# A change to a kernel

A Trainium2 kernel in raw Bass. Each change is traced through the code before it is run; then its result is given, and at the end why.

## The inputs

The reference program's inputs, by name, type and shape:

~~~text
L0_attn_x: float32 [16, 512, 128]
L0_attn_sf_w: float32 [128, 128]
L0_attn_sf_b: float32 [128]
L0_attn_mask: float32 [128, 128]
L0_attn_wq: float32 [128, 128]
L0_attn_bq: float32 [128]
L0_attn_wk: float32 [128, 128]
L0_attn_bk: float32 [128]
L0_attn_wv: float32 [128, 128]
L0_attn_bv: float32 [128]
L0_attn_wo: float32 [128, 128]
L0_attn_bo: float32 [128]
L0_attn_ff1_w: float32 [512, 128]
L0_attn_ff1_b: float32 [512]
L0_attn_ff2_w: float32 [128, 512]
L0_attn_ff2_b: float32 [128]
L0_attn_g1: float32 [128]
L0_attn_b1: float32 [128]
L0_attn_g2: float32 [128]
L0_attn_b2: float32 [128]
L0_attn_g3: float32 [128]
L0_attn_b3: float32 [128]
L0_ffn_wg: float32 [32, 128]
L0_ffn_w1: float32 [32, 128, 128]
L0_ffn_w2: float32 [32, 128, 128]
L0_ffn_w3: float32 [32, 128, 128]
L0_ffn_sw1: float32 [128, 128]
L0_ffn_sw2: float32 [128, 128]
L0_ffn_sw3: float32 [128, 128]
~~~

## The kernel

This version passes the check below. Parts that the changes do not touch are left out, as marked.

~~~python
from contextlib import ExitStack
import concourse.bass as bass
from concourse import mybir
FP32 = mybir.dt.float32
BF16 = mybir.dt.bfloat16
I32 = mybir.dt.int32
U32 = mybir.dt.uint32
ALU = mybir.AluOpType
ACT = mybir.ActivationFunctionType
AX = mybir.AxisListType.X
P = 128
NB, SEQ, D = 16, 512, 128
TILES = SEQ // P
NH, DH = 16, 8
FFC = 4
NE, TOPK, GROUPS, TOPG = 32, 4, 8, 4
GE = NE // GROUPS
NTOK = NB * SEQ
CAP = int(1.25 * NTOK * TOPK / NE)
CT = CAP // P
W_AT, ID_AT, SUM_AT = D, D + NE, D + NE + 1
ROW = D + NE + 2
SLOTS = 20
PARTS_Q = (0, 1, 2, 0, 1, 0)
PARTS_K = (0, 0, 0, 1, 1, 2)
NS = len(PARTS_Q)
SIDES, NH2, DEPTH_S = 2, NH // 2, 8
DIAGONAL, WIDE, REST = (0, 2), (1, 3), 4
LN_EPS, SUM_EPS = 1e-5, 1e-9
PE_AT = {"t1": -18, "sf": -15, "t2": -10, "q": -9, "k": -7, "v": -5, "pv": (5, 6, 7, 7), "by_token": 9, "ct": 27, "wo": 29, "t3": 35, "ff1": (36, 37, 37, 38), "ff2": (41, 41, 42, 42), "t4": 48, "logits": 52, "counts": 66}
ACT_AT = {"n1T": -18, "n2T": -10, "q_out": -9, "k_out": -7, "q_part2": -7, "k_part2": -6, "save": 6, "ctT": 28, "n3T": 35, "h1": (36, 37, 37, 38), "x2T": 48, "exp": 55}
DVE_AT = {"stats0": -23, "aggr0": -22, "norm0": -19, "x1": -15, "stats1": -14, "aggr1": -13, "norm1": -11, "v_out": -3, "den": 9, "rden": 10, "ctx": 11, "xm": 29, "stats2": 31, "aggr2": 32, "norm2": 34, "xf": 42, "stats3": 43, "aggr3": 45, "norm3": 47, "lg": 52, "group_max": 53, "group_top": 54, "group_four": 55, "group_mark": 56, "group_left": 57, "masked": 58, "top": 59, "top_four": 60, "top_mark": 61, "sel": 62, "weight_sum": 63, "row": 64, "pos": 67, "carry": 68, "slots8": 68, "idx": 69}
POOL_AT = {"xsf": -21, "rstd0": -22, "rstd1": -12, "x1b": -8, "xfb": -8, "q_less1": -8, "k_less1": -6, "q_less2": -6, "k_less2": -5, "rstd2": 32, "xs": 31, "rstd3": 46, "row": 69, "scatter": (73, 74, 74, 75, 77, 77, 78, 78, 78, 79, 80, 81, 82, 83, 84, 85)}
TAKEN_MARK = float(2 ** 22)
OUT_OF_REACH = 3e38
class Batch:
    def __init__(self, r, k, copies=2):
        self.r, self.k, self.copies = r, k, copies
        self.n = copies * r + k
        self.par = k % copies
        self.half = r + k // copies
    def shift(self, by):
        return Batch(self.r, self.k + by, self.copies)
    def live(self):
        return not isinstance(self.n, int) or 0 <= self.n < NB
def after(engine, semaphore, value):
    if isinstance(value, int) and value <= 0:
        return
    engine.wait_ge(semaphore, value)
def due(b, slot, at):
    sequence = b.shift(-(at // SLOTS))
    return sequence if at % SLOTS == slot and sequence.live() else None
def done_before(sequence, at, other):
    count = sequence.n - (other - at) // SLOTS
    return min(count, NB) if isinstance(count, int) else count
def run_sequences(iteration):
    for b in range(-2, NB + 4):
        iteration(Batch(0, b))
def build(nc, x, sfT, maskT, wqT, wkT, wvT, woT, ff1T, ff2T, sf_b, bq, bk, bv, bo, ff1_b, ff2_b,
          g1, b1, g2, b2, g3, b3, wgT, w1, w2, w3, sw1, sw2, sw3, out):
    x_v = x.rearrange("b (t p) d -> b p t d", p=P)
    out_v = out.rearrange("b (t p) d -> b p t d", p=P)
    slots = nc.dram_tensor("slots", [NE * NTOK, ROW], FP32, kind="Internal").ap()
    slots_v = slots.rearrange("(e n p) r -> e p n r", e=NE, p=P)[:, :, 0:CT, :]
    x2 = nc.dram_tensor("x2", [NTOK, D], FP32, kind="Internal").ap()
    x2_v = x2.rearrange("(b t p) d -> b p t d", p=P, t=TILES)
    y4 = nc.dram_tensor("y4", [(NTOK + CAP) * TOPK + NE, D], FP32, kind="Internal").ap()
    y4_v = y4[0:NTOK * TOPK, :].rearrange("(b t p k) d -> b p t k d", p=P, t=TILES, k=TOPK)
    y4_half = y4[0:NTOK * TOPK, :].rearrange("(h p c) d -> h p c d", p=P, c=TILES * TOPK // 2)
    xT = nc.dram_tensor("xT", [NB, D, SEQ], FP32, kind="Internal").ap()
    with ExitStack() as ctx:
        place = ctx
        def sb(name, shape, dt=FP32):
            return place.enter_context(nc.sbuf_tensor(name, shape, dt))
        def pair(name, shape, dt=FP32):
            return [sb(f"{name}_{i}", shape, dt) for i in range(2)]
        def sem(name):
            return ctx.enter_context(nc.semaphore(name))
        SFT, MASKT, SFW = sb("SFT", [P, D]), sb("MASKT", [P, D]), sb("SFW", [P, D])
        WQ, WK, WV, WO = sb("WQ", [P, D]), sb("WK", [P, D]), sb("WV", [P, D]), sb("WO", [P, D])
        FF1, FF2 = sb("FF1", [P, FFC * P]), sb("FF2", [P, FFC, D])
        WG = sb("WG", [P, NE])
        SW1, SW2, SW3 = sb("SW1", [P, D]), sb("SW2", [P, D]), sb("SW3", [P, D])
        SFB, BV, BO, FF2B = sb("SFB", [P, D]), sb("BV", [P, D]), sb("BO", [P, D]), sb("FF2B", [P, D])
        BQ, BK, BQS = sb("BQ", [P, 1]), sb("BK", [P, 1]), sb("BQS", [P, 1])
        G1, B1, G2, B2 = sb("G1", [P, 1]), sb("B1", [P, 1]), sb("G2", [P, 1]), sb("B2", [P, 1])
        G3, B3, FF1B = sb("G3", [P, 1]), sb("B3", [P, 1]), sb("FF1B", [P, FFC])
        IDENT = sb("IDENT", [P, P])
        CAUSAL = sb("CAUSAL", [P, 2 * P])
        EARLIER, ALLONE = sb("EARLIER", [P, P], BF16), sb("ALLONE", [P, P], BF16)
        NEGHALF, EPS, ZERO, STEP = (sb(n, [P, TILES]) for n in ("NEGHALF", "EPS", "ZERO", "STEP"))
        IOTA_I = sb("IOTA_I", [P, NE], I32)
        IOTA_E = sb("IOTA_E", [P, NE])
        TOK_I, TOK = sb("TOK_I", [P, CT], I32), sb("TOK", [P, CT])
        FILL = sb("FILL", [P, CT, ROW])
        TICK, WARM = sb("TICK", [P, 1]), sb("WARM", [P, TILES])
# ... lines 97 to 100 left out
        XM = sb("XM", [P, TILES, D])
        XS = sb("XS", [P, TILES, D])
        NORM_C, NORM_D = sb("NORM_C", [P, TILES, D]), sb("NORM_D", [P, TILES, D])
        NORM = [NORM_C, NORM_C, NORM_D]
        NORMT_C, NORMT_D = sb("NORMT_C", [P, SEQ]), sb("NORMT_D", [P, SEQ])
        NORMT = [NORMT_C, NORMT_C, NORMT_D]
        STATS = [sb(f"STATS{i}", [P, TILES, 6]) for i in range(4)]
        MV = [sb(f"MV{i}", [P, TILES, 2]) for i in range(4)]
        VE = [sb(f"VE{i}", [P, TILES]) for i in range(4)]
        RSTD = [sb(f"RSTD{i}", [P, TILES]) for i in range(4)]
        QF, KF = sb("QF", [P, SEQ]), sb("KF", [P, SEQ])
        QP = [sb(f"QP{i}", [P, SEQ], BF16) for i in range(3)]
        KP = [sb(f"KP{i}", [P, SEQ], BF16) for i in range(3)]
        QS, KS = pair("QS", [P, NH2, SEQ], BF16), pair("KS", [P, NH2, SEQ], BF16)
        VONE = pair("VONE", [P, TILES, NH, DH + 1])
        ATT = pair("ATT", [P, 4, TILES * SEQ])
        OSB = sb("OSB", [P, SEQ])
        DEN, RDEN = sb("DEN", [P, TILES, 4]), sb("RDEN", [P, TILES, 4])
        CTX, CTXT = sb("CTX", [P, TILES, D]), sb("CTXT", [P, SEQ])
        H1 = sb("H1", [P, FFC, SEQ])
        ROWS = pair("ROWS", [P, TILES, ROW])
        X2T = sb("X2T", [P, SEQ])
        LG, ML = sb("LG", [P, TILES, NE]), sb("ML", [P, TILES, NE])
        GM, GM8 = sb("GM", [P, TILES, GROUPS]), sb("GM8", [P, TILES, 8])
        GR, KG = sb("GR", [P, TILES, GROUPS]), sb("KG", [P, TILES, GROUPS])
        RMAX, NRMAX = sb("RMAX", [P, TILES]), sb("NRMAX", [P, TILES])
        M8 = sb("M8", [P, TILES, 8])
        MR = sb("MR", [P, TILES, NE])
        SEL = sb("SEL", [P, TILES + 1, NE], BF16)
        EXWM, ZW = sb("EXWM", [P, 2, TILES, NE]), sb("ZW", [P, 2, TILES])
        EX, WM = EXWM[:, 0, :, :], EXWM[:, 1, :, :]
        PB = sb("PB", [P, TILES, NE])
        CARRY = sb("CARRY", [P, NE])
        D8 = sb("D8", [P, TILES, 8])
        IDX = pair("IDX", [P, TILES, TOPK], I32)
        SC = ctx.enter_context(nc.psum_tensor("SC", [P, 4, 512], FP32))
        O = ctx.enter_context(nc.psum_tensor("O", [P, 512], FP32))
        LA = ctx.enter_context(nc.psum_tensor("LA", [P, 512], FP32))
        LB = ctx.enter_context(nc.psum_tensor("LB", [P, 512], FP32))
        LC = ctx.enter_context(nc.psum_tensor("LC", [P, 512], FP32))
# ... lines 141 to 148 left out
        setup_pool, setup_dve, setup_act = sem("setup_pool"), sem("setup_dve"), sem("setup_act")
# ... lines 150 to 161 left out
        def att_head(hg, side, h):
            return ATT[hg % 2][:, SIDES * side + h, :]
        def att_diagonal(hg, side, h):
            return att_head(hg, side, h).rearrange("p (k q) -> p k q", k=TILES)[:, :, 0:P]
        def att_wide(hg, h):
            return ATT[hg % 2][:, h::2, 2 * P:8 * P].rearrange("p s (k q) -> p s k q", k=2)[:, :, :, 0:2 * P]
        def att_rest(hg):
            return ATT[hg % 2][:, :, :].rearrange("p s (k q) -> p (s k) q", k=2)[:, :, P:2 * P]
# ... lines 170 to 178 left out
        def by_side(dst, src):
            return [(dst[SIDES * 32 * i:SIDES * 32 * (i + 1), :],
                     src.rearrange("(d h i) o -> i d h o", d=DH, i=SIDES)[i]) for i in range(SIDES)]
# ... lines 182 to 188 left out
                   (SW3[:, :], sw3)]
        FIRST_IN, QKV_IN = 16 * len(first_sp + first_act), 16 * len(qkv_sp + qkv_act)
        REST_IN = 16 * len(rest_sp)
        SETUP_POOL, SETUP_DVE = 16, 7
        BANDS = ((0, TILES), (TILES, 2 * TILES), (2 * TILES, CT))
        STACKED = 16 * 2 * NS
        SENT = 16 * TILES * TOPK
        seq_block = seq_scope.enter_context(nc.Block())
        @seq_block.sync
        def _(sp):
            sp.dma_start(X[0][:, :, :], x_v[0]).then_inc(x_in[0], 16)
            for dst, src in first_sp:
                sp.dma_start(dst, src, allow_slow_non_contiguous=True).then_inc(first_in, 16)
            for dst, src in qkv_sp:
                sp.dma_start(dst, src, allow_slow_non_contiguous=True).then_inc(qkv_in, 16)
            for dst, src in rest_sp:
                sp.dma_start(dst, src, allow_slow_non_contiguous=True).then_inc(rest_in, 16)
            def iteration(b):
                c, e, nxt = b.shift(1), b.shift(-2), b.shift(2)
                if nxt.live() and not (isinstance(nxt.n, int) and nxt.n == 0):
                    after(sp, x_used, nxt.n - 1)
                    sp.dma_start(X[nxt.par][:, :, :], x_v[bass.ds(nxt.n, 1)].rearrange("o p t d -> (o p) t d")
                                 ).then_inc(x_in[nxt.par], 16)
                if e.live():
                    sp.wait_ge(x2_ready, e.n + 1)
                    sp.dma_start(x2_v[bass.ds(e.n, 1)].rearrange("o p t d -> (o p) t d"),
                                 ROWS[e.par][:, :, 0:D]).then_inc(x2_stored[e.par], 16)
                    sp.wait_ge(x2T_ready, e.n + 1)
                    sp.dma_start(xT[bass.ds(e.n, 1)].rearrange("o d t -> (o d) t"), X2T[:, :]).then_inc(xT_saved, 16)
                if c.live():
                    after(sp, sc_ready, SLOTS * (c.n - 1))
                    if c.n < 2:
                        sp.wait_ge(stacks_zeroed, 2 * (c.n + 1))
                    for part in range(3):
                        for stack, parts, order, ready in (
                                (QS, QP, PARTS_Q, (q01_ready, q2_ready, q3_ready)),
                                (KS, KP, PARTS_K, (k01_ready, k2_ready, k3_ready))):
                            sp.wait_ge(ready[part], c.n + 1)
                            for at in range(NS):
                                if order[at] == part:
                                    sp.dma_start(
                                        stack[c.par][at:P:DEPTH_S, :, :],
                                        parts[part][:, :].rearrange_multi_partition(
                                            "(g h) t -> g h t", g=SIDES * DH).to_physical()
                                    ).then_inc(stack_in[c.par], 16)
            run_sequences(iteration)
        @seq_block.gpsimd
        def _(pool):
            nc.gpsimd.memset(IDENT[:, :], 0.0).then_inc(setup_pool, 1)
            nc.gpsimd.memset(CAUSAL[:, :], 1.0).then_inc(setup_pool, 1)
            nc.gpsimd.memset(EARLIER[:, :], 1.0).then_inc(setup_pool, 1)
            nc.gpsimd.memset(NEGHALF[:, :], -0.5).then_inc(setup_pool, 1)
            nc.gpsimd.memset(EPS[:, :], LN_EPS).then_inc(setup_pool, 1)
            nc.gpsimd.memset(ZERO[:, :], 0.0).then_inc(setup_pool, 1)
            nc.gpsimd.memset(STEP[:, :], float(TOPK * SEQ)).then_inc(setup_pool, 1)
            nc.gpsimd.iota(IOTA_I[:, :], pattern=[[1, NE]], base=0, channel_multiplier=0).then_inc(setup_pool, 1)
            nc.gpsimd.iota(TOK_I[:, :], pattern=[[TOPK * P, CT]], base=0, channel_multiplier=TOPK).then_inc(setup_pool, 1)
            pool.wait_ge(setup_pool, 9)
            nc.gpsimd.affine_select(out=IDENT[:, :], in_=IDENT[:, :], compare_op=ALU.not_equal, fill=1.0, base=0,
                                    pattern=[[-1, P]], channel_multiplier=1).then_inc(setup_pool, 1)
            causal2 = CAUSAL[:, :].rearrange("p (a q) -> p a q", a=2)
            nc.gpsimd.affine_select(out=causal2, in_=causal2, compare_op=ALU.is_ge, fill=0.0, base=0,
                                    pattern=[[0, 2], [1, P]], channel_multiplier=-1).then_inc(setup_pool, 1)
            nc.gpsimd.affine_select(out=EARLIER[:, :], in_=EARLIER[:, :], compare_op=ALU.is_ge, fill=0.0, base=0,
                                    pattern=[[1, P]], channel_multiplier=-1).then_inc(setup_pool, 1)
            nc.gpsimd.tensor_copy(IOTA_E[:, :], IOTA_I[:, :]).then_inc(setup_pool, 1)
            nc.gpsimd.tensor_copy(TOK[:, :], TOK_I[:, :]).then_inc(setup_pool, 1)
            pool.wait_ge(setup_pool, 14)
            nc.gpsimd.affine_select(out=EARLIER[:, :], in_=EARLIER[:, :], compare_op=ALU.not_equal, fill=TAKEN_MARK, base=0,
                                    pattern=[[-1, P]], channel_multiplier=1).then_inc(setup_pool, 1)
            nc.gpsimd.tensor_scalar(CARRY[:, :], IOTA_E[:, :], float(NTOK), None, ALU.mult).then_inc(setup_pool, 1)
            def rstd(i, b):
                pool.wait_ge(aggr_done[i], b.n + 1)
                nc.gpsimd.tensor_tensor(VE[i][:, :], MV[i][:, :, 1], EPS[:, :], ALU.add).then_inc(eps_added[i], 1)
                pool.wait_ge(eps_added[i], b.n + 1)
                nc.gpsimd.tensor_tensor(RSTD[i][:, :], VE[i][:, :], NEGHALF[:, :], ALU.pow
                                        ).then_inc(rstd_ready[i], 1)
            def row_bc(vec):
                return vec[:, :].unsqueeze(1).to_broadcast([P, TILES, D])
# ... lines 268 to 341 left out
        def _(dve):
# ... lines 343 to 345 left out
            def set_up(n, s):
                if (n, s) == (-2, 18):
                    dve.wait_ge(first_in, FIRST_IN)
                    nc.vector.tensor_tensor(SFW[:, :], SFT[:, :], MASKT[:, :], ALU.mult).then_inc(sfw_ready, 1)
                if (n, s) == (-1, 1):
                    dve.wait_ge(qkv_in, QKV_IN)
# ... lines 352 to 355 left out
                if (n, s) == (-1, 9):
                    nc.vector.memset(QS[1][:, :, :], 0.0).then_inc(stacks_zeroed, 1)
                    nc.vector.memset(KS[1][:, :, :], 0.0).then_inc(stacks_zeroed, 1)
                if (n, s) == (-1, 10):
                    nc.vector.memset(O[:, :], 0.0).then_inc(setup_dve, 1)
                    for i in range(2):
                        nc.vector.memset(VONE[i][:, :, :, DH:DH + 1], 1.0).then_inc(setup_dve, 1)
                    nc.vector.memset(ALLONE[:, :], 1.0).then_inc(setup_dve, 1)
                    nc.vector.memset(SEL[:, :, :], 0.0).then_inc(setup_dve, 1)
                    nc.vector.memset(FILL[:, :, :], 0.0).then_inc(stacks_zeroed, 1)
                if (n, s) == (-1, 18):
                    dve.wait_ge(stacks_zeroed, 5)
                    dve.wait_ge(setup_pool, SETUP_POOL)
                    nc.vector.memset(FILL[:, :, SUM_AT], 1.0).then_inc(setup_dve, 1)
                    nc.vector.tensor_scalar(FILL[:, :, ID_AT], TOK[:, :], float(TOPK * NTOK), None, ALU.add
                                            ).then_inc(setup_dve, 1)
            def stats(i, src):
                for t in range(TILES):
                    last = nc.vector.bn_stats(STATS[i][:, t, :], src[:, t, :])
                return last
            def aggregate(i):
                for t in range(TILES):
                    last = nc.vector.bn_aggr(MV[i][:, t, :], STATS[i][:, t, :])
                last.then_inc(aggr_done[i], 1)
            def normalise(i, dst, src, b):
                dve.wait_ge(rstd_ready[i], b.n + 1)
                for t in range(TILES):
                    last = nc.vector.tensor_scalar(dst[:, t, 0:D], src[:, t, :], MV[i][:, t, 0:1],
                                                   RSTD[i][:, t:t + 1], ALU.subtract, ALU.mult)
                return last
            def tiles(psum):
                return psum[:, :].rearrange("p (t d) -> p t d", t=TILES)
# ... lines 388 to 416 left out
            def iteration(b):
                for s in range(SLOTS):
# ... lines 419 to 441 left out
                        owed, last = owed or last is not None, None
                    if c := due(b, s, DVE_AT["v_out"]):
                        if c.n == 0:
                            dve.wait_ge(setup_dve, SETUP_DVE - 2)
                        dve.wait_ge(v_done, c.n + 1)
                        after(dve, pv_done, 4 * (c.n - 1))
                        nc.vector.tensor_tensor(
                            VONE[c.par][:, :, :, 0:DH], LA[:, :].rearrange("p (t h c) -> p t h c", t=TILES, h=NH),
                            BV[:, :].rearrange("p (h c) -> p h c", h=NH).unsqueeze(1).to_broadcast(
                                [P, TILES, NH, DH]), ALU.add).then_inc(v_ready, 1)
                        owed, last = owed or last is not None, None
                    for step, name in enumerate(("den", "rden", "ctx")):
# ... lines 454 to 598 left out
            def save_context(b, hg):
                act.wait_ge(pv_done, 4 * b.n + hg + 1)
                after(act, ot_done, 4 * b.n + hg)
                nc.scalar.copy(OSB[:, :], O[:, :]).then_inc(o_saved, 1)
# ... lines 603 to 685 left out
        def _(pe):
            pe.wait_ge(setup_pool, SETUP_POOL)
            LA_USERS = {"t1": (n1T_ready, 1, 1), "logits": (lg_ready, 1, 1), "sf": (x1_ready, 1, 1),
                        "t2": (n2T_ready, 1, 1), "q": (q01_ready, 1, 1), "k": (k01_ready, 1, 1),
                        "v": (v_ready, 1, 1), "counts": (pos_ready, 1, 1)}
            LB_USERS = {"ct": (ctT_ready, 1, 1), "wo": (xm_ready, 1, 1),
                        "t3": (n3T_ready, 1, 1), "ff2": (xf_ready, 1, 1)}
            LC_USERS = {"t4": (x2T_ready, 1, 1)}
# ... lines 694 to 696 left out
            def start_of(user):
                if user.startswith("by_token"):
                    return PE_AT["by_token"] + 5 * int(user[-1])
                at = PE_AT[user.split("_")[0]]
                return at[int(user[-1]) if user.startswith("ff1") else 0] if isinstance(at, tuple) else at
            def bank_read(users, user, sequence):
                start = start_of(user)
                others = sorted((name for name in users if name != user),
                                key=lambda name: (start - start_of(name)) % SLOTS)
                for name in others[:1] if not isinstance(sequence.n, int) else others:
                    semaphore, counts, which = users[name]
                    count = done_before(sequence, start, start_of(name))
                    if not isinstance(count, int) or count > 0:
                        pe.wait_ge(semaphore, counts * (count - 1) + which)
            def transposes(psum, src):
                for t in range(TILES):
                    last = nc.tensor.transpose(psum[:, t * P:(t + 1) * P], src(t), IDENT[:, :])
                return last
            def by_token(psum, srcT, weight, width):
                for t in range(TILES):
                    last = nc.tensor.matmul(psum[:, t * width:(t + 1) * width], srcT[:, t * P:(t + 1) * P],
                                            weight, start=True, stop=True)
                return last
# ... lines 720 to 731 left out
                def block(h, side, at, key, query, count):
                    rows = slice(P // SIDES * side, P // SIDES * (side + 1))
                    return nc.tensor.matmul(SC[:, bank + side, at:at + count * P],
                                            k[rows, 2 * hg + h, key * P:(key + 1) * P],
                                            q[rows, 2 * hg + h, query * P:(query + count) * P], start=True, stop=True)
# ... lines 737 to 764 left out
            def context_by_token(b, hg):
                pe.wait_ge(o_saved, 4 * b.n + hg + 1)
                bank_read(LC_USERS, f"by_token_{hg}", b)
                transposes(LC, lambda t: OSB[:, t * P:(t + 1) * P]).then_inc(ot_done, 1)
# ... lines 769 to 859 left out
        seq_scope.close()
        moe_scope = ExitStack()
        place = moe_scope
        DEEP, YDEEP = 4, 6
        def ring(name, shape, dt=FP32, n=DEEP):
            return [sb(f"{name}_{i}", shape, dt) for i in range(n)]
        W1, W2, W3 = ring("W1", [P, D]), ring("W2", [P, D]), ring("W3", [P, D])
        LIST, OUTB = ring("LIST", [P, CT, ROW]), ring("OUTB", [P, CT, D])
        TAKEN, RANK, IDS = ring("TAKEN", [P, CT, NE], FP32, 2), ring("RANK", [P, CT], FP32, 2), ring("IDS", [P, CT], I32)
        RSUM, WT = ring("RSUM", [P, CT], FP32, 2), ring("WT", [P, CT])
        XE, SH, HT = pair("XE", [P, SEQ]), pair("SH", [P, SEQ]), pair("HT", [P, SEQ])
        XSH, X2B = pair("XSH", [P, SEQ]), pair("X2B", [P, TILES, D])
        ZX = sb("ZX", [P, NB, TILES, D])
        Y4, RES = ring("Y4", [P, TILES, TOPK, D], FP32, YDEEP), ring("RES", [P, TILES, D], FP32, YDEEP)
        SUMS = 8
        FSTATS, FMV = ring("FSTATS", [P, TILES, 6], FP32, SUMS), ring("FMV", [P, TILES, 2], FP32, SUMS)
        FVE, FRSTD, FSHIFT = (ring(n, [P, TILES], FP32, SUMS) for n in ("FVE", "FRSTD", "FSHIFT"))
        list_in = [sem(f"list_in{i}") for i in range(DEEP)]
        shared_in = [sem("shared_in0"), sem("shared_in1")]
        scattered = [sem(f"scattered{i}") for i in range(DEEP)]
        (tr_done, xe_ready, h_done, silu_done, ht_ready, ffn_done, out_saved, taken_ready, rank_ready, ids_ready) = (
            sem(n) for n in ("tr_done", "xe_ready", "h_done", "silu_done", "ht_ready", "ffn_done", "out_saved",
                             "taken_ready", "rank_ready", "ids_ready"))
        rsum_ready, wt_ready = sem("rsum_ready"), sem("wt_ready")
        y_in = [sem(f"y_in{i}") for i in range(YDEEP)]
        out_stored = [sem(f"out_stored{i}") for i in range(YDEEP)]
        (high_ready, low_ready, four_ready, total_done, fstats_done, faggr_done, feps_added, frstd_ready, shift_ready, res_ready) = (
            sem(n) for n in ("high_ready", "low_ready", "four_ready", "total_done", "fstats_done", "faggr_done", "feps_added",
                             "frstd_ready", "shift_ready", "res_ready"))
        SHARED = -1
        CHUNKS = []
        for e in range(NE):
            CHUNKS += [(e, 0, 4), (e, 4, 4), (e, 8, 2), (SHARED, 2 * (e % 2), 2)]
        PER = len(CHUNKS) // NE
        NCH = len(CHUNKS)
        OWN = [k for k, ch in enumerate(CHUNKS) if ch[0] != SHARED]
        LISTED, SCATTERED = 16 * 4, 16 * CT
        T_BANK, H1_BANK = [SC[:, 0, :], SC[:, 1, :]], [SC[:, 2, :], SC[:, 3, :]]
        H3_BANK, OUT_BANK = [LA[:, :], LB[:, :]], [LC[:, :], O[:, :]]
        SUM_BANK = [*T_BANK, *H1_BANK, *H3_BANK, *OUT_BANK]
        block = moe_scope.enter_context(nc.Block())
        @block.sync
        def _(sp):
            for i in range(2):
                sp.wait_ge(rows_sent[i], SENT * NB // 2)
                sp.wait_ge(x2_stored[i], 16 * NB // 2)
            sp.wait_ge(xT_saved, 16 * NB)
            for e in range(NE):
                q = e % DEEP
                after(sp, out_saved, (e - DEEP) * PER + 3)
                sp.dma_start(LIST[q][:, :, :], slots_v[e]).then_inc(list_in[q], 16)
                for dst, src in ((W1, w1), (W3, w3), (W2, w2)):
                    sp.dma_start(dst[q][:, :], src[e]).then_inc(list_in[q], 16)
                if e % 2 == 0:
                    p = e // 2
                    after(sp, out_saved, (p - 2) * 2 * PER + 2 * PER)
                    sp.dma_start(XSH[p % 2][:, :], xT[p]).then_inc(shared_in[p % 2], 16)
                    sp.dma_start(X2B[p % 2][:, :, :], x2_v[p]).then_inc(shared_in[p % 2], 16)
            for q in range(DEEP):
                sp.wait_ge(scattered[q], SCATTERED * NE // DEEP)
            for b in range(NB):
                after(sp, total_done, b - YDEEP + 1)
                sp.dma_start(Y4[b % YDEEP][:, :, :, :], y4_v[b]).then_inc(y_in[b % YDEEP], 16)
        @block.gpsimd
        def _(pool):
            pool.wait_ge(y4_zeroed, 16 * 2 * NB)
            for k, (e, tile0, n) in enumerate(CHUNKS):
                if e == SHARED:
                    continue
                q = e % DEEP
                if tile0 == 0:
                    pool.wait_ge(ids_ready, e + 1)
                pool.wait_ge(out_saved, k + 1)
                for tile in range(tile0, tile0 + n):
                    pool.indirect_dma_start(
                        out=y4[:, :], out_offset=bass.IndirectOffsetOnAxis(ap=IDS[q][:, tile:tile + 1], axis=0),
                        in_=OUTB[q][:, tile, :], in_offset=None,
                    ).then_inc(scattered[q], 16)
            def rstd(a):
                q = a % SUMS
                pool.wait_ge(faggr_done, a + 1)
                nc.gpsimd.tensor_tensor(FVE[q][:, :], FMV[q][:, :, 1], EPS[:, :], ALU.add).then_inc(feps_added, 1)
                pool.wait_ge(feps_added, a + 1)
                after(pool, res_ready, a - SUMS + 1)
                nc.gpsimd.tensor_tensor(FRSTD[q][:, :], FVE[q][:, :], NEGHALF[:, :], ALU.pow).then_inc(frstd_ready, 1)
            for b in range(NB + 3):
                if b < NB:
                    y = Y4[b % YDEEP]
                    pool.wait_ge(y_in[b % YDEEP], 16 * (b // YDEEP + 1))
                    nc.gpsimd.tensor_tensor(y[:, :, 2, :], y[:, :, 2, :], y[:, :, 3, :], ALU.add).then_inc(low_ready, 1)
                if b >= 3:
                    rstd(b - 3)
        @block.scalar
        def _(act):
            def evacuate(j):
                k = OWN[j]
                n = CHUNKS[k][2] * P
                act.wait_ge(tr_done, j + 1)
                if j >= 2:
                    act.wait_ge(h_done, OWN[j - 2] + 1)
                nc.scalar.copy(XE[j % 2][:, 0:n], T_BANK[j % 2][:, 0:n]).then_inc(xe_ready, 1)
            evacuate(0)
            for k, (e, tile0, n) in enumerate(CHUNKS):
                if k + 1 in OWN:
                    evacuate(OWN.index(k + 1))
                act.wait_ge(h_done, k + 1)
                after(act, ht_ready, k - 1)
                nc.scalar.activation(SH[k % 2][:, 0:n * P], H1_BANK[k % 2][:, 0:n * P], ACT.Silu
                                     ).then_inc(silu_done, 1)
            for b in range(NB):
                act.wait_ge(shift_ready, b + 1)
                after(act, out_stored[b % YDEEP], 16 * (b // YDEEP))
                for t in range(TILES):
                    last = nc.scalar.activation(RES[b % YDEEP][:, t, :], SUM_BANK[b % SUMS][:, t * P:(t + 1) * P],
                                                ACT.Identity, bias=FSHIFT[b % SUMS][:, t:t + 1],
                                                scale=FRSTD[b % SUMS][:, t:t + 1])
                last.then_inc(res_ready, 1)
                act.wait_ge(res_ready, b + 1)
                act.dma_start(out_v[b], RES[b % YDEEP][:, :, :]).then_inc(out_stored[b % YDEEP], 16)
            for i, stored in enumerate(out_stored):
                act.wait_ge(stored, 16 * len(range(i, NB, YDEEP)))
        @block.vector
        def _(dve):
            def destinations(e):
# ... lines 984 to 988 left out
                nc.vector.scalar_tensor_tensor(out=WT[q][:, :], in0=LIST[q][:, :, W_AT + e], scalar=-1.0,
                                               in1=RSUM[r][:, :], op0=ALU.mult, op1=ALU.mult).then_inc(wt_ready, 1)
                if later == 0:
                    nc.vector.tensor_copy(IDS[q][:, :], LIST[q][:, :, ID_AT]).then_inc(ids_ready, 1)
                    return
                nc.vector.tensor_scalar(TAKEN[r][:, :, 0:later], LIST[q][:, :, W_AT + e + 1:W_AT + NE], 0.0, None,
                                        ALU.is_le).then_inc(taken_ready, 1)
                dve.wait_ge(taken_ready, e + 1)
                nc.vector.tensor_reduce(RANK[r][:, :], TAKEN[r][:, :, 0:later], AX, ALU.add).then_inc(rank_ready, 1)
                dve.wait_ge(rank_ready, e + 1)
                nc.vector.tensor_tensor(IDS[q][:, :], RANK[r][:, :], LIST[q][:, :, ID_AT], ALU.add
                                        ).then_inc(ids_ready, 1)
            def save(k):
                e, tile0, n = CHUNKS[k]
                dve.wait_ge(ffn_done, k + 1)
                src = OUT_BANK[k % 2][:, 0:n * P].rearrange("p (t d) -> p t d", d=D)
                if e == SHARED:
                    p = k // (2 * PER)
                    dve.wait_ge(shared_in[p % 2], 32 * (p // 2 + 1))
                    nc.vector.tensor_tensor(ZX[:, p, tile0:tile0 + n, :], src, X2B[p % 2][:, tile0:tile0 + n, :],
                                            ALU.add).then_inc(out_saved, 1)
                else:
                    dve.wait_ge(wt_ready, e + 1)
                    nc.vector.tensor_tensor(
                        OUTB[e % DEEP][:, tile0:tile0 + n, :], src,
                        WT[e % DEEP][:, tile0:tile0 + n].unsqueeze(2).to_broadcast([P, n, D]), ALU.mult
                    ).then_inc(out_saved, 1)
            for k, (e, tile0, n) in enumerate(CHUNKS):
# ... lines 1017 to 1020 left out
                nc.vector.tensor_tensor(HT[k % 2][:, 0:n * P], SH[k % 2][:, 0:n * P], H3_BANK[k % 2][:, 0:n * P],
                                        ALU.mult).then_inc(ht_ready, 1)
                if k > 0:
                    save(k - 1)
            save(NCH - 1)
            for b in range(NB + 4):
                if b < NB:
                    y = Y4[b % YDEEP]
                    dve.wait_ge(y_in[b % YDEEP], 16 * (b // YDEEP + 1))
                    nc.vector.tensor_tensor(y[:, :, 0, :], y[:, :, 0, :], y[:, :, 1, :], ALU.add
                                            ).then_inc(high_ready, 1)
                a = b - 1
                if 0 <= a < NB:
                    y = Y4[a % YDEEP]
                    dve.wait_ge(high_ready, a + 1)
                    dve.wait_ge(low_ready, a + 1)
                    nc.vector.tensor_tensor(y[:, :, 0, :], y[:, :, 0, :], y[:, :, 2, :], ALU.add
                                            ).then_inc(four_ready, 1)
                a = b - 4
                if a >= 0:
                    q = a % SUMS
                    dve.wait_ge(frstd_ready, a + 1)
                    nc.vector.scalar_tensor_tensor(out=FSHIFT[q][:, :], in0=FMV[q][:, :, 0], scalar=-1.0,
                                                   in1=FRSTD[q][:, :], op0=ALU.mult, op1=ALU.mult
                                                   ).then_inc(shift_ready, 1)
                a = b - 2
                if 0 <= a < NB:
                    q = a % SUMS
                    dve.wait_ge(total_done, a + 1)
                    after(dve, faggr_done, a - SUMS + 1)
                    for t in range(TILES):
                        last = nc.vector.bn_stats(FSTATS[q][:, t, :], SUM_BANK[q][:, t * P:(t + 1) * P])
                    last.then_inc(fstats_done, 1)
                    dve.wait_ge(fstats_done, a + 1)
                    after(dve, res_ready, a - SUMS + 1)
                    for t in range(TILES):
# ... lines 1057 to 1059 left out
        def _(pe):
            def transpose(j):
                e, tile0, n = CHUNKS[OWN[j]]
                if tile0 == 0:
                    pe.wait_ge(list_in[e % DEEP], LISTED * (e // DEEP + 1))
                after(pe, xe_ready, j - 1)
                for t in range(n):
                    last = nc.tensor.transpose(T_BANK[j % 2][:, t * P:(t + 1) * P], LIST[e % DEEP][:, tile0 + t, 0:D],
                                               IDENT[:, :])
                last.then_inc(tr_done, 1)
            def up(k):
                e, tile0, n = CHUNKS[k]
                if e == SHARED:
                    p = k // (2 * PER)
                    pe.wait_ge(shared_in[p % 2], 32 * (p // 2 + 1))
                    moving, first_w, third_w = XSH[p % 2][:, tile0 * P:(tile0 + n) * P], SW1, SW3
                else:
                    j = OWN.index(k)
                    pe.wait_ge(xe_ready, j + 1)
                    moving, first_w, third_w = XE[j % 2][:, 0:n * P], W1[e % DEEP], W3[e % DEEP]
                after(pe, ht_ready, k - 1)
                nc.tensor.matmul(H1_BANK[k % 2][:, 0:n * P], first_w[:, :], moving, start=True, stop=True)
                nc.tensor.matmul(H3_BANK[k % 2][:, 0:n * P], third_w[:, :], moving, start=True, stop=True
                                 ).then_inc(h_done, 1)
            def down(k):
                e, tile0, n = CHUNKS[k]
                pe.wait_ge(ht_ready, k + 1)
                after(pe, out_saved, k - 1)
                for t in range(n):
                    last = nc.tensor.matmul(OUT_BANK[k % 2][:, t * P:(t + 1) * P], HT[k % 2][:, t * P:(t + 1) * P],
                                            (SW2 if e == SHARED else W2[e % DEEP])[:, :], start=True, stop=True)
                last.then_inc(ffn_done, 1)
            transpose(0)
            for k in range(NCH):
                if k + 1 in OWN:
                    transpose(OWN.index(k + 1))
                up(k)
                if k > 0:
                    down(k - 1)
            down(NCH - 1)
            for b in range(NB):
                y = Y4[b % YDEEP]
                if b == 0:
                    pe.wait_ge(out_saved, NCH)
                after(pe, res_ready, b - SUMS + 1)
                nc.tensor.matmul(SUM_BANK[b % SUMS], IDENT[:, :], ZX[:, b, :, :], start=True, stop=False)
                pe.wait_ge(four_ready, b + 1)
                nc.tensor.matmul(SUM_BANK[b % SUMS], IDENT[:, :], y[:, :, 0, :], start=False, stop=True
                                 ).then_inc(total_done, 1)
        moe_scope.close()
_INS = ["x", "sfT", "maskT", "wqT", "wkT", "wvT", "woT", "ff1T", "ff2T", "sf_b", "bq", "bk", "bv", "bo", "ff1_b",
        "ff2_b", "g1", "b1", "g2", "b2", "g3", "b3", "wgT", "w1", "w2", "w3", "sw1", "sw2", "sw3"]
def kernel(**inputs):
# ... lines 1113 to 1118 left out
    def by_width(w):
        w = _np.asarray(w)
        return w.reshape(NH, DH, -1).transpose(1, 0, 2).reshape(w.shape[0], -1)
    def col(v):
        return _np.asarray(v).reshape(-1, 1)
# ... lines 1124 to 1132 left out
    for name in _INS:
        v = _np.ascontiguousarray(laid[name])
        arrays[f"in_{name}_dram"] = v
        args.append(nc.dram_tensor(f"in_{name}_dram", v.shape, _mybir.dt.from_np(v.dtype), kind="ExternalInput").ap())
    args.append(nc.dram_tensor("out_0_dram", (NB, SEQ, D), _mybir.dt.float32, kind="ExternalOutput").ap())
# ... lines 1138 to 1141 left out
~~~

## The check

Each version is built for the chip and then run in the instruction-level simulator with its race detector on. The run must end, and the outputs must be finite and agree with the reference within bounds. A version can fail by a data race, a semaphore race, a deadlock, NaN or inf, wrong values, a read of memory that it has not written, or a refusal by the build. The simulator fills memory that was never written with NaN and refuses most reads of bytes that still belong to an earlier tile. The race detector takes semaphore waits and drains, with what follows from them, as order. Queue order serves between TensorE's matmuls and transposes, except in the row-tile case below; on another engine it does not order a compute instruction's write after an earlier compute instruction's read, whatever the distance. It also counts as data races, when nothing orders them, two engines on one PSUM bank and 32-partition quadrant, reads included; two matmuls from different row tiles of one tiling mode into one bank and quadrant; and two Pool instructions in which different Q7 cores both read or both write the same 16 partitions, the cores being counted from each operand's start partition. A wait on an engine's compute instruction covers its earlier compute instructions. Most reads of SBUF or PSUM bytes last written under another tensor's name are refused, padding included.

## Change 1, to the kernel above

~~~diff
--- before.py
+++ after.py
@@ -59,14 +59,15 @@
 def build(nc, x, sfT, maskT, wqT, wkT, wvT, woT, ff1T, ff2T, sf_b, bq, bk, bv, bo, ff1_b, ff2_b,
           g1, b1, g2, b2, g3, b3, wgT, w1, w2, w3, sw1, sw2, sw3, out):
     x_v = x.rearrange("b (t p) d -> b p t d", p=P)
-    out_v = out.rearrange("b (t p) d -> b p t d", p=P)
+    out_v = out.rearrange("b (p t) d -> b p t d", p=P)
     slots = nc.dram_tensor("slots", [NE * NTOK, ROW], FP32, kind="Internal").ap()
     slots_v = slots.rearrange("(e n p) r -> e p n r", e=NE, p=P)[:, :, 0:CT, :]
     x2 = nc.dram_tensor("x2", [NTOK, D], FP32, kind="Internal").ap()
     x2_v = x2.rearrange("(b t p) d -> b p t d", p=P, t=TILES)
-    y4 = nc.dram_tensor("y4", [(NTOK + CAP) * TOPK + NE, D], FP32, kind="Internal").ap()
-    y4_v = y4[0:NTOK * TOPK, :].rearrange("(b t p k) d -> b p t k d", p=P, t=TILES, k=TOPK)
+    y4 = nc.dram_tensor("y4", [NTOK * TOPK + CAP, D], FP32, kind="Internal").ap()
     y4_half = y4[0:NTOK * TOPK, :].rearrange("(h p c) d -> h p c d", p=P, c=TILES * TOPK // 2)
+    y4_planes = y4[0:NTOK * TOPK, :].rearrange("(k b p t) d -> k p b t d", k=TOPK, b=NB, p=P)
+    x2_rows = x2.rearrange("(b p t) d -> b p t d", p=P, t=TILES)
     xT = nc.dram_tensor("xT", [NB, D, SEQ], FP32, kind="Internal").ap()
     with ExitStack() as ctx:
         place = ctx
@@ -189,7 +190,7 @@
                    (SW3[:, :], sw3)]
         FIRST_IN, QKV_IN = 16 * len(first_sp + first_act), 16 * len(qkv_sp + qkv_act)
         REST_IN = 16 * len(rest_sp)
-        SETUP_POOL, SETUP_DVE = 16, 7
+        SETUP_POOL, SETUP_DVE = 16, 8
         BANDS = ((0, TILES), (TILES, 2 * TILES), (2 * TILES, CT))
         STACKED = 16 * 2 * NS
         SENT = 16 * TILES * TOPK
@@ -240,9 +241,9 @@
             nc.gpsimd.memset(NEGHALF[:, :], -0.5).then_inc(setup_pool, 1)
             nc.gpsimd.memset(EPS[:, :], LN_EPS).then_inc(setup_pool, 1)
             nc.gpsimd.memset(ZERO[:, :], 0.0).then_inc(setup_pool, 1)
-            nc.gpsimd.memset(STEP[:, :], float(TOPK * SEQ)).then_inc(setup_pool, 1)
+            nc.gpsimd.memset(STEP[:, :], float(SEQ)).then_inc(setup_pool, 1)
             nc.gpsimd.iota(IOTA_I[:, :], pattern=[[1, NE]], base=0, channel_multiplier=0).then_inc(setup_pool, 1)
-            nc.gpsimd.iota(TOK_I[:, :], pattern=[[TOPK * P, CT]], base=0, channel_multiplier=TOPK).then_inc(setup_pool, 1)
+            nc.gpsimd.iota(TOK_I[:, :], pattern=[[P, CT]], base=0, channel_multiplier=1).then_inc(setup_pool, 1)
             pool.wait_ge(setup_pool, 9)
             nc.gpsimd.affine_select(out=IDENT[:, :], in_=IDENT[:, :], compare_op=ALU.not_equal, fill=1.0, base=0,
                                     pattern=[[-1, P]], channel_multiplier=1).then_inc(setup_pool, 1)
@@ -356,7 +357,7 @@
                 if (n, s) == (-1, 9):
                     nc.vector.memset(QS[1][:, :, :], 0.0).then_inc(stacks_zeroed, 1)
                     nc.vector.memset(KS[1][:, :, :], 0.0).then_inc(stacks_zeroed, 1)
-                if (n, s) == (-1, 10):
+                if (n, s) == (-1, 13):
                     nc.vector.memset(O[:, :], 0.0).then_inc(setup_dve, 1)
                     for i in range(2):
                         nc.vector.memset(VONE[i][:, :, :, DH:DH + 1], 1.0).then_inc(setup_dve, 1)
@@ -367,6 +368,7 @@
                     dve.wait_ge(stacks_zeroed, 5)
                     dve.wait_ge(setup_pool, SETUP_POOL)
                     nc.vector.memset(FILL[:, :, SUM_AT], 1.0).then_inc(setup_dve, 1)
+                    nc.vector.memset(FILL[:, :, W_AT:W_AT + NE], 1.0).then_inc(setup_dve, 1)
                     nc.vector.tensor_scalar(FILL[:, :, ID_AT], TOK[:, :], float(TOPK * NTOK), None, ALU.add
                                             ).then_inc(setup_dve, 1)
             def stats(i, src):
@@ -442,7 +444,7 @@
                         owed, last = owed or last is not None, None
                     if c := due(b, s, DVE_AT["v_out"]):
                         if c.n == 0:
-                            dve.wait_ge(setup_dve, SETUP_DVE - 2)
+                            dve.wait_ge(setup_dve, 5)
                         dve.wait_ge(v_done, c.n + 1)
                         after(dve, pv_done, 4 * (c.n - 1))
                         nc.vector.tensor_tensor(
@@ -860,7 +862,7 @@
         seq_scope.close()
         moe_scope = ExitStack()
         place = moe_scope
-        DEEP, YDEEP = 4, 6
+        DEEP, YDEEP = 4, 4
         def ring(name, shape, dt=FP32, n=DEEP):
             return [sb(f"{name}_{i}", shape, dt) for i in range(n)]
         W1, W2, W3 = ring("W1", [P, D]), ring("W2", [P, D]), ring("W3", [P, D])
@@ -870,7 +872,8 @@
         XE, SH, HT = pair("XE", [P, SEQ]), pair("SH", [P, SEQ]), pair("HT", [P, SEQ])
         XSH, X2B = pair("XSH", [P, SEQ]), pair("X2B", [P, TILES, D])
         ZX = sb("ZX", [P, NB, TILES, D])
-        Y4, RES = ring("Y4", [P, TILES, TOPK, D], FP32, YDEEP), ring("RES", [P, TILES, D], FP32, YDEEP)
+        YA, YB = sb("YA", [P, NB, TILES, D]), sb("YB", [P, NB, TILES, D])
+        RES = ring("RES", [P, TILES, D], FP32, YDEEP)
         SUMS = 8
         FSTATS, FMV = ring("FSTATS", [P, TILES, 6], FP32, SUMS), ring("FMV", [P, TILES, 2], FP32, SUMS)
         FVE, FRSTD, FSHIFT = (ring(n, [P, TILES], FP32, SUMS) for n in ("FVE", "FRSTD", "FSHIFT"))
@@ -881,10 +884,11 @@
             sem(n) for n in ("tr_done", "xe_ready", "h_done", "silu_done", "ht_ready", "ffn_done", "out_saved",
                              "taken_ready", "rank_ready", "ids_ready"))
         rsum_ready, wt_ready = sem("rsum_ready"), sem("wt_ready")
-        y_in = [sem(f"y_in{i}") for i in range(YDEEP)]
+        ya_in, yb_in = [sem(f"ya_in{i}") for i in range(4)], [sem(f"yb_in{i}") for i in range(4)]
+        last_in = [sem(f"last_in{i}") for i in range(NB // 2)]
         out_stored = [sem(f"out_stored{i}") for i in range(YDEEP)]
-        (high_ready, low_ready, four_ready, total_done, fstats_done, faggr_done, feps_added, frstd_ready, shift_ready, res_ready) = (
-            sem(n) for n in ("high_ready", "low_ready", "four_ready", "total_done", "fstats_done", "faggr_done", "feps_added",
+        (pair_done, zx_added, total_done, fstats_done, faggr_done, feps_added, frstd_ready, shift_ready, res_ready) = (
+            sem(n) for n in ("pair_done", "zx_added", "total_done", "fstats_done", "faggr_done", "feps_added",
                              "frstd_ready", "shift_ready", "res_ready"))
         SHARED = -1
         CHUNKS = []
@@ -914,12 +918,21 @@
                     p = e // 2
                     after(sp, out_saved, (p - 2) * 2 * PER + 2 * PER)
                     sp.dma_start(XSH[p % 2][:, :], xT[p]).then_inc(shared_in[p % 2], 16)
-                    sp.dma_start(X2B[p % 2][:, :, :], x2_v[p]).then_inc(shared_in[p % 2], 16)
-            for q in range(DEEP):
-                sp.wait_ge(scattered[q], SCATTERED * NE // DEEP)
-            for b in range(NB):
-                after(sp, total_done, b - YDEEP + 1)
-                sp.dma_start(Y4[b % YDEEP][:, :, :, :], y4_v[b]).then_inc(y_in[b % YDEEP], 16)
+                    sp.dma_start(X2B[p % 2][:, :, :], x2_rows[p]).then_inc(shared_in[p % 2], 16)
+            def experts_written(e):
+                for q in range(DEEP):
+                    sp.wait_ge(scattered[q], SCATTERED * len(range(q, e + 1, DEEP)))
+            for rank, tile, landed in ((3, YA, ya_in), (2, YB, yb_in), (1, YA, ya_in)):
+                experts_written(NE - 1 - rank)
+                for g in range(4):
+                    if rank == 1:
+                        sp.wait_ge(pair_done, 4 * g + 4)
+                    sp.dma_start(tile[:, 4 * g:4 * g + 4, :, :], y4_planes[rank, :, 4 * g:4 * g + 4]
+                                 ).then_inc(landed[g], 16)
+            experts_written(NE - 1)
+            for i in range(NB // 2):
+                sp.wait_ge(pair_done, 2 * i + 2)
+                sp.dma_start(YB[:, 2 * i:2 * i + 2, :, :], y4_planes[0, :, 2 * i:2 * i + 2]).then_inc(last_in[i], 16)
         @block.gpsimd
         def _(pool):
             pool.wait_ge(y4_zeroed, 16 * 2 * NB)
@@ -942,13 +955,8 @@
                 pool.wait_ge(feps_added, a + 1)
                 after(pool, res_ready, a - SUMS + 1)
                 nc.gpsimd.tensor_tensor(FRSTD[q][:, :], FVE[q][:, :], NEGHALF[:, :], ALU.pow).then_inc(frstd_ready, 1)
-            for b in range(NB + 3):
-                if b < NB:
-                    y = Y4[b % YDEEP]
-                    pool.wait_ge(y_in[b % YDEEP], 16 * (b // YDEEP + 1))
-                    nc.gpsimd.tensor_tensor(y[:, :, 2, :], y[:, :, 2, :], y[:, :, 3, :], ALU.add).then_inc(low_ready, 1)
-                if b >= 3:
-                    rstd(b - 3)
+            for b in range(NB):
+                rstd(b)
         @block.scalar
         def _(act):
             def evacuate(j):
@@ -996,8 +1004,9 @@
                 dve.wait_ge(taken_ready, e + 1)
                 nc.vector.tensor_reduce(RANK[r][:, :], TAKEN[r][:, :, 0:later], AX, ALU.add).then_inc(rank_ready, 1)
                 dve.wait_ge(rank_ready, e + 1)
-                nc.vector.tensor_tensor(IDS[q][:, :], RANK[r][:, :], LIST[q][:, :, ID_AT], ALU.add
-                                        ).then_inc(ids_ready, 1)
+                nc.vector.scalar_tensor_tensor(out=IDS[q][:, :], in0=RANK[r][:, :], scalar=float(NTOK),
+                                               in1=LIST[q][:, :, ID_AT], op0=ALU.mult, op1=ALU.add
+                                               ).then_inc(ids_ready, 1)
             def save(k):
                 e, tile0, n = CHUNKS[k]
                 dve.wait_ge(ffn_done, k + 1)
@@ -1023,28 +1032,21 @@
                 if k > 0:
                     save(k - 1)
             save(NCH - 1)
-            for b in range(NB + 4):
-                if b < NB:
-                    y = Y4[b % YDEEP]
-                    dve.wait_ge(y_in[b % YDEEP], 16 * (b // YDEEP + 1))
-                    nc.vector.tensor_tensor(y[:, :, 0, :], y[:, :, 0, :], y[:, :, 1, :], ALU.add
-                                            ).then_inc(high_ready, 1)
-                a = b - 1
-                if 0 <= a < NB:
-                    y = Y4[a % YDEEP]
-                    dve.wait_ge(high_ready, a + 1)
-                    dve.wait_ge(low_ready, a + 1)
-                    nc.vector.tensor_tensor(y[:, :, 0, :], y[:, :, 0, :], y[:, :, 2, :], ALU.add
-                                            ).then_inc(four_ready, 1)
-                a = b - 4
+            dve.wait_ge(out_saved, NCH)
+            for b in range(NB):
+                dve.wait_ge(pair_done, b + 1)
+                nc.vector.tensor_tensor(ZX[:, b, :, :], SUM_BANK[b % SUMS].rearrange("p (t d) -> p t d", t=TILES),
+                                        ZX[:, b, :, :], ALU.add).then_inc(zx_added, 1)
+            for b in range(NB + 2):
+                a = b - 2
                 if a >= 0:
                     q = a % SUMS
                     dve.wait_ge(frstd_ready, a + 1)
                     nc.vector.scalar_tensor_tensor(out=FSHIFT[q][:, :], in0=FMV[q][:, :, 0], scalar=-1.0,
                                                    in1=FRSTD[q][:, :], op0=ALU.mult, op1=ALU.mult
                                                    ).then_inc(shift_ready, 1)
-                a = b - 2
-                if 0 <= a < NB:
+                a = b
+                if a < NB:
                     q = a % SUMS
                     dve.wait_ge(total_done, a + 1)
                     after(dve, faggr_done, a - SUMS + 1)
@@ -1072,7 +1074,8 @@
                 if e == SHARED:
                     p = k // (2 * PER)
                     pe.wait_ge(shared_in[p % 2], 32 * (p // 2 + 1))
-                    moving, first_w, third_w = XSH[p % 2][:, tile0 * P:(tile0 + n) * P], SW1, SW3
+                    moving = XSH[p % 2][:, :].rearrange("d (q f) -> d f q", f=TILES)[:, tile0:tile0 + n, :]
+                    first_w, third_w = SW1, SW3
                 else:
                     j = OWN.index(k)
                     pe.wait_ge(xe_ready, j + 1)
@@ -1097,15 +1100,28 @@
                 if k > 0:
                     down(k - 1)
             down(NCH - 1)
+            def lay(b, tile, start, stop):
+                return nc.tensor.matmul(SUM_BANK[b % SUMS], IDENT[:, :], tile[:, b, :, :], start=start, stop=stop)
+            def rest_of(b):
+                pe.wait_ge(zx_added, b + 1 + (SUMS if b < SUMS else 0))
+                after(pe, res_ready, b - SUMS + 1)
+                lay(b, ZX, True, False)
+                pe.wait_ge(ya_in[b // 4], 32)
+                lay(b, YA, False, False)
+            pe.wait_ge(out_saved, NCH)
             for b in range(NB):
-                y = Y4[b % YDEEP]
-                if b == 0:
-                    pe.wait_ge(out_saved, NCH)
-                after(pe, res_ready, b - SUMS + 1)
-                nc.tensor.matmul(SUM_BANK[b % SUMS], IDENT[:, :], ZX[:, b, :, :], start=True, stop=False)
-                pe.wait_ge(four_ready, b + 1)
-                nc.tensor.matmul(SUM_BANK[b % SUMS], IDENT[:, :], y[:, :, 0, :], start=False, stop=True
-                                 ).then_inc(total_done, 1)
+                after(pe, zx_added, b - SUMS + 1)
+                pe.wait_ge(ya_in[b // 4], 16)
+                lay(b, YA, True, False)
+                pe.wait_ge(yb_in[b // 4], 16)
+                lay(b, YB, False, True).then_inc(pair_done, 1)
+            for b in range(SUMS):
+                rest_of(b)
+            for b in range(NB):
+                pe.wait_ge(last_in[b // 2], 16)
+                lay(b, YB, False, True).then_inc(total_done, 1)
+                if 0 <= b - 4 < NB - SUMS:
+                    rest_of(b - 4 + SUMS)
         moe_scope.close()
 _INS = ["x", "sfT", "maskT", "wqT", "wkT", "wvT", "woT", "ff1T", "ff2T", "sf_b", "bq", "bk", "bv", "bo", "ff1_b",
         "ff2_b", "g1", "b1", "g2", "b2", "g3", "b3", "wgT", "w1", "w2", "w3", "sw1", "sw2", "sw3"]
~~~

### Trace

1. The diff in order.
 - `out_v` becomes `(p t)`. `y4` has NTOK*TOPK+CAP rows. `y4_v` becomes `y4_planes`, and `x2_rows` is added.
 - `SETUP_DVE` goes from 7 to 8; STEP and `TOK_I` are divided by TOPK.
 - A block of memsets (O, VONE, ALLONE, SEL, FILL) moves from slot 10 to 13. FILL's W columns are set to 1.0. The `v_out` wait is spelled 5.
 - YDEEP is 4; Y4 gives way to YA and YB. Semaphores `ya_in`, `yb_in`, `last_in`, `pair_done`, `zx_added` are new.
 - SP loads planes by rank. Pool loses its adds. IDS becomes RANK*NTOK+ID.
 - DVE adds a PSUM pair sum into ZX. The shared chunks read XSH with stride 4. PE has pair, rest and last passes over SUM_BANK.

2. Token layout. `TOK_I` is now p+128t and STEP 512, both a quarter of before. IDs are formed from TOK and STEP in omitted lines of `scatter`/`iteration`; if linear in the two, ID is the token number. IDS = rank*8192 + token. Plane row `(k b p t)` is k*8192 + 512b + 4p + t, so partition p, column t holds token 4p+t. ZX must agree: XSH viewed `d (q f) -> d f q` feeds tokens 4q+f, `down` puts q on partitions for column f, and X2B comes from `x2_rows` with the same order. `out_v` stores `RES[p,t]` to 4p+t. All four agree. The moving operand is [128,2,128] against an output of 256 columns; it has 256 elements, and its partitions come from dim 0.

3. Bounds of y4. Does a fill row leave the tensor? FILL's W is 1.0, `ALU.is_le` 0.0 gives 0, so RANK is 0 and ID is 32768+n with n at most 1279 (CAP is 1280). The last row is 34047 and the tensor has 34048. Expert 31 copies the ID, with the same range. A real row has at most three later selected experts, so it ends below 32768. WT of a fill row is no longer zero, but its x columns are zero, so the product with the expert output is finite and lands in rows nobody reads.

4. Set-up counts. O, two VONE, ALLONE and SEL make 5 at slot 13; SUM, W and ID at slot 18 make 8, equal to `SETUP_DVE`. FILL's zeroing still brings `stacks_zeroed` to 5 before slot 18 waits on it. `v_out` for sequence 0 is at −5+2, slot 17 of n=−1, after slot 13. In DVE_AT nothing falls between slots 10 and 13 at n=−1 that needs these buffers (norm1 of sequence 0 is slot 9).

5. Space. YA and YB take 32 KiB each, RES 8 KiB: 72 KiB against 60. The MoE scope:
 - W rings 6144, LIST 25920, OUTB 20480, TAKEN to WT about 3040.
 - XE/SH/HT 12288, XSH/X2B 8192, ZX 32768, YA/YB 65536, RES 8192, statistics about 1410.
 That is about 184000 bytes. The printed lasting tensors add about 20400 (FILL 6480). The total is about 204400 of the roughly 212990 that the Trainium skill's SBUF page leaves after the DMA scratch. More than 7 KiB remains.

6. Can a plane be read before its rows are in? `rank` counts later selected experts, so rank 3 exists only for experts up to 28. `experts_written(28)` waits for 8 rounds on `scattered[0]` and 7 on the others, each 160. Can expert 29 fill in for expert 25 on `scattered[1]`? The Trainium skill's DMA page warns of exactly that sharing. Expert 29's scatter waits `ids_ready` 30, after DVE overwrites `IDS[1]`, which expert 25's scatters read. The DVE wait guarding that overwrite is in omitted lines of `destinations` or the chunk loop. The reuse of IDS and OUTB is unchanged, so the new intermediate wait rests on that order. Zeros in y4 precede every scatter through `y4_zeroed`, hence precede SP.

7. YA and YB reuse. `ya_in[g]` reaches 16 with rank 3 and 32 with rank 1. The rank 1 load waits `pair_done` 4g+4, after PE's reads of YA group g and its waits for 16. The rank 0 load into YB waits `pair_done` 2i+2, and `last_in[i]` has one increment of 16. Each first reader follows a DMA under the same name.

8. PE's passes by hand. First pass, b=0: bank 0, YA started, YB stopped, `pair_done` 1. DVE adds bank 0 to ZX[0], `zx_added` 1. b=8 waits `zx_added` 1 before restarting bank 0; b=15 waits 8. Rest of 0 waits 9, when pair 8 has left bank 0; rest of 7 waits 16. Last pass: after b=4, `rest_of(8)` waits `zx_added` 9 and `res_ready` 1; after b=11, `rest_of(15)` waits `res_ready` 8. lay(12) follows `rest_of(12)`, issued at b=8. Each bank carries one open group at a time. At the start `out_saved` NCH covers the old readers of all eight banks.

9. Cycles? `rest_of(8)` needs result 0, so shift 0, which DVE issues at b=2 after statistics 0 and 1, needing `total_done` 2; PE has given 5. In general result i needs `total_done` i+2 while PE has given i+5. SP's rank 1 loads need pairs that use only ranks 3 and 2, loaded earlier on SP. No cycle.

10. Other engines. The ZX add has one PSUM input and one SBUF input, which the Trainium skill's PSUM page allows; `out_saved` NCH covers the save. Pool's removed adds take `low_ready` with them, and no printed line still waits on it. Statistics and shift keep their distance of two, and the FSHIFT overwrite sits behind the aggregate's `res_ready` wait. RES with four slots uses `out_stored` 16*(b//4), and the final waits use the same range.

11. Do two scatters meet in y4? Before, a fill row's id was 32768+4n+31−e, different for neighbouring experts. Now experts e and e+1 both write 32768+n for a slot that is fill in both. Pool issues e+1 after `out_saved` and `ids_ready`, not after e's completion, and the Trainium skill says DMAs on one queue are not ordered. No printed line orders these writes; no line reads those rows, so values cannot suffer. Whether it counts depends on whether the indirect targets are compared row by row. Plane reads beside later scatters touch disjoint rows. This stays open.

12. Weighing. Layout, counts, banks and waits agree on every trip traced. The riskiest new access is the plane load while later experts still scatter; `experts_written(NE - 1 - rank)` closes it by actual rows. The common fill rows are the one overlap without an order, harmless to values. A pass is the likelier outcome, with a data race in y4 as the main alternative.

Verdict before the run: it passes the check (chance of passing: 63 in 100).

### Result

The version failed with a data race.

~~~text
RaceCondition: Single-core race (core 0)
WRITE(y4) without proper synchronization with prior op WRITE(y4) that updates scattered0 to 144, but this WRITE only waited on scattered0 >= 0. Both are SDMA packets (numbered per (queue, engine) ring, over the whole run, in the order their producers registered them): prior is packet #264 on SWDGE queue 0 (qPoolDynamic) engine 4; current is packet #274 on SWDGE queue 0 (qPoolDynamic) engine 4: same ring (engine 4), but no packet from #264 up to (not including) #274 carries DMB or WB, and a bit on the later packet itself orders nothing before it. Remedy: DMB or WB on the earlier packet (or one  [cut]
Prior Instruction I-14077 :  PL DMACopy out=[dt.float32@y4_set:[[128, 34048], [1, 128]]] in=[dt.float32@OUTB_0_set+1024:[[1280, 128], [1, 128]], dt.int32@IDS_0_set+8:[[10, 128], [1, 1]], R[Pool_last_index_14075]] queue=qPoolDynamic mode=Copy oob_is_err=True cce_op=AluOpType.bypass single_packet=False ant_dge_precooked=False  update:S[scattered0]+=16
Current Instruction I-14111 :  PL DMACopy out=[dt.float32@y4_set:[[128, 34048], [1, 128]]] in=[dt.float32@OUTB_1_set+1024:[[1280, 128], [1, 128]], dt.int32@IDS_1_set+8:[[10, 128], [1, 1]], R[Pool_last_index_14109]] queue=qPoolDynamic mode=Copy oob_is_err=True cce_op=AluOpType.bypass single_packet=False ant_dge_precooked=False  update:S[scattered1]+=16
~~~

## Trying a fix

Step 11 found this fault. I-14077 scatters tile 2 of `OUTB_0`, raising `scattered0` to 144. I-14111 scatters tile 2 of `OUTB_1`, having waited on `scattered0` >= 0. Packets #264 and #274 write a common fill row unordered. Pool must wait for the preceding expert's full count.

~~~diff
--- before.py
+++ after.py
@@ -943,4 +943,6 @@
                 if tile0 == 0:
                     pool.wait_ge(ids_ready, e + 1)
+                    if e > 0:
+                        pool.wait_ge(scattered[(e - 1) % DEEP], SCATTERED * ((e - 1) // DEEP + 1))
                 pool.wait_ge(out_saved, k + 1)
                 for tile in range(tile0, tile0 + n):
~~~

Each expert's scatters start after all ten of the preceding expert's have landed, so all shared fill rows are written in order; within one expert the rows differ. The awaited scatters are issued earlier on Pool, so no cycle arises. Expert e+3, next on the awaited semaphore, is issued after the wait. Space and row numbers stay. The remaining risk is a fault in the final plane loads or bank passes that this race hid. Chance of passing: 82 in 100.

The patched version passed the check.

The pass confirms that ordering neighbouring experts' scatters ends the race. It prints no rows, and the patched version was not run on a chip. The wait orders more than needed: real rows differ already, yet neighbouring experts' scatters no longer overlap. The fill ids could instead be kept apart, with more rows in `y4`. "tile 2" is wrong: 144 is 9*16, and the offsets 1024 and 8 give tile 8.

## Why change 1 failed

Two DMA writes to the same bytes are not ordered by sharing one ring; the Trainium skill's DMA page says so, and its cure is a completion wait between them. Before the change a fill id was 32768+4n+31-e, different for experts less than four apart. Experts four apart share a slot of `IDS` and `OUTB`, whose reuse likely waits in left-out lines. A chip's output is not harmed, for `y4_planes` stops before row 32768.

The trace in hindsight. Step 11 reached the fault and left it open because it "depends on whether the indirect targets are compared row by row". The passing kernel settles that question. Each of its 320 expert scatters has `out=y4[:, :]`, and no printed line makes Pool wait for a neighbouring expert's `scattered`; a comparison of whole tensors would have failed that kernel. So the targets are compared by row, and by step 11's own arithmetic the rows coincide.

The check lists a data race as a failure of its own, beside wrong values, so step 12's "harmless to values" did not support a pass. Step 3 met RANK 0 for fill rows and asked only about bounds and finite values, not whether the ids were still distinct between experts.

The patched version passes with the new plane loads, the bank passes and their waits as steps 6 to 9 traced them, so the shared fill rows were the only fault that the check found.

To carry over. When a change alters the ids of padding rows that are scattered, compute the ids of two neighbouring scatters and see if any coincide without a semaphore wait; rows nobody reads still count as a race to this checker.
